# Reordered start-up: the load order on the sync queue, the slots of the V and U fills, and a fold of the FFN weight parts done in four separate stages

A Trainium2 kernel in raw Bass, reviewed for correctness before it was run.

## The reference

~~~python
import numpy as np
import jax
import jax.numpy as jnp
def _softmax(x, axis=-1):
    return jax.nn.softmax(x, axis=axis)
def _gelu(x):
    return jax.nn.gelu(x, approximate=True)
def _silu(x):
    return jax.nn.silu(x)
def _sigmoid(x):
    return jax.nn.sigmoid(x)
def _layernorm(x, axis=-1, eps=1e-05):
    m = jnp.mean(x, axis=axis, keepdims=True)
    v = jnp.var(x, axis=axis, keepdims=True)
    return (x - m) / jnp.sqrt(v + eps)
def _scatter_add(tgt, idx, src, axis=0):
    return tgt.at[idx].add(src)
def _segment_sum(src, seg, n):
    return jax.ops.segment_sum(src, seg, n)
kernel_name = 'mk_xattn_ffn_d1_seqx_r2_6088c4'
def setup_inputs(seed: int=0):
    np.random.seed(seed)
    _w = jnp.asarray
    def _rec_inputs():
        import jax
        import jax.numpy as jnp
        _rk = jax.random.key(seed)
        x = -0.0002928 + 1 * jax.random.normal(jax.random.fold_in(_rk, 1), (2, 2048, 512), jnp.float32)
        _lenS = 2048 - jax.random.randint(jax.random.fold_in(_rk, 7), (2,), 0, max(1, 2048 // 4) + 1, jnp.int32)
        _lenS2 = 128 - jax.random.randint(jax.random.fold_in(_rk, 8), (2,), 0, max(1, 128 // 4) + 1, jnp.int32)
        _ctx_1024P = jax.random.normal(jax.random.fold_in(_rk, 11), (2, 16, 512), jnp.float32)
        _ctx_1024c = jax.random.dirichlet(jax.random.fold_in(_rk, 511), 0.3 * jnp.ones((16,), jnp.float32), (2, 128))
        _ctx_1024t = jnp.einsum('bsk,bkd->bsd', _ctx_1024c, _ctx_1024P)
        _ctx_1024t = _ctx_1024t * jax.lax.rsqrt(jnp.mean(jnp.square(_ctx_1024t)) + 1e-12) * 0.953939
        ctx_1024 = -1.39393e-06 + 0.999914 * (_ctx_1024t + 0.3 * jax.random.normal(jax.random.fold_in(_rk, 611), (2, 128, 512), jnp.float32))
        _validS = jnp.arange(2048)[None, :] < _lenS[:, None]
        _validS2 = jnp.arange(128)[None, :] < _lenS2[:, None]
        _causal = jnp.tril(jnp.ones((2048, 2048), dtype=bool))
        mask_Bx1xSxS2_fk0 = jnp.where(jnp.broadcast_to(_validS2[:, None, None, :], (2, 1, 2048, 128)), 0.0, 1.0).astype(jnp.float32)
        return (x, ctx_1024, mask_Bx1xSxS2_fk0)
    x, ctx_1024, mask_Bx1xSxS2_fk0 = _rec_inputs()
    def _L0_xattn_setup():
        import jax, jax.numpy as jnp
        import numpy as np
        MODEL_SIZE = 512
        H = 16
        KEY_SIZE = MODEL_SIZE // H
        key = jax.random.key(seed)
        ks = jax.random.split(key, 12)
        B, Q, K, D = (2, 1024, 1024, MODEL_SIZE)
        s = 1.0 / np.sqrt(D)
        inp = {'decoder_output': jax.random.normal(ks[0], (B, Q, D), jnp.float32), 'encoder_output': jax.random.normal(ks[1], (B, K, D), jnp.float32), 'mask': jax.random.randint(ks[2], (B, 1, Q, K), 0, 2).astype(jnp.float32), 'wq_w': jax.random.normal(ks[3], (D, D), jnp.float32) * s, 'wq_b': jnp.zeros((D,), jnp.float32), 'wk_w': jax.random.normal(ks[4], (D, D), jnp.float32) * s, 'wk_b': jnp.zeros((D,), jnp.float32), 'wv_w': jax.random.normal(ks[5], (D, D), jnp.float32) * s, 'wv_b': jnp.zeros((D,), jnp.float32), 'wo_w': jax.random.normal(ks[6], (D, D), jnp.float32) * s, 'wo_b': jnp.zeros((D,), jnp.float32)}
        return inp
    _L0_xattn_all = _L0_xattn_setup()
    _L0_xattn_in = {k: v for k, v in _L0_xattn_all.items() if k in ('wq_w', 'wq_b', 'wk_w', 'wk_b', 'wv_w', 'wv_b', 'wo_w', 'wo_b')}
    del _L0_xattn_all
    def _L0_ffn_setup():
        import jax, jax.numpy as jnp
        import numpy as np
        B, N, D = (4, 1024, 512)
        SPARSITY = 0.01
        key = jax.random.key(seed)
        k1, k2, k3 = jax.random.split(key, 3)
        x = jax.random.normal(k1, (B, N, D), dtype=jnp.float32)
        spatial = jax.random.normal(k2, (D, D), dtype=jnp.float32) * 0.02
        freq = jnp.fft.fft(spatial, axis=-1)
        k = int(D * SPARSITY)
        mag = jnp.abs(freq)
        kth = jax.lax.top_k(mag, k)[0][:, -1:]
        w_sparse = jnp.where(mag >= kth, freq, 0.0 + 0j)
        bias = jax.random.normal(k3, (D,), dtype=jnp.float32) * 0.01
        return {'x': x, 'w_freq_real': jnp.real(w_sparse).astype(jnp.float32), 'w_freq_imag': jnp.imag(w_sparse).astype(jnp.float32), 'bias': bias}
    _L0_ffn_all = _L0_ffn_setup()
    _L0_ffn_in = {k: v for k, v in _L0_ffn_all.items() if k in ('w_freq_real', 'w_freq_imag', 'bias')}
    del _L0_ffn_all
    return {'x': x, 'ctx_1024': ctx_1024, 'mask_Bx1xSxS2_fk0': mask_Bx1xSxS2_fk0, 'L0_xattn_wq_w': _L0_xattn_in['wq_w'], 'L0_xattn_wq_b': _L0_xattn_in['wq_b'], 'L0_xattn_wk_w': _L0_xattn_in['wk_w'], 'L0_xattn_wk_b': _L0_xattn_in['wk_b'], 'L0_xattn_wv_w': _L0_xattn_in['wv_w'], 'L0_xattn_wv_b': _L0_xattn_in['wv_b'], 'L0_xattn_wo_w': _L0_xattn_in['wo_w'], 'L0_xattn_wo_b': _L0_xattn_in['wo_b'], 'L0_ffn_w_freq_real': _L0_ffn_in['w_freq_real'], 'L0_ffn_w_freq_imag': _L0_ffn_in['w_freq_imag'], 'L0_ffn_bias': _L0_ffn_in['bias']}
def reference(x, ctx_1024, mask_Bx1xSxS2_fk0, L0_xattn_wq_w, L0_xattn_wq_b, L0_xattn_wk_w, L0_xattn_wk_b, L0_xattn_wv_w, L0_xattn_wv_b, L0_xattn_wo_w, L0_xattn_wo_b, L0_ffn_w_freq_real, L0_ffn_w_freq_imag, L0_ffn_bias):
    import jax
    import jax.numpy as jnp
    def _L0_xattn_ref(decoder_output, encoder_output, mask, wq_w, wq_b, wk_w, wk_b, wv_w, wv_b, wo_w, wo_b):
        import jax, jax.numpy as jnp
        import numpy as np
        MODEL_SIZE = 512
        H = 16
        KEY_SIZE = MODEL_SIZE // H
        B, Qs, D = decoder_output.shape
        Ks = encoder_output.shape[1]
        q = decoder_output @ wq_w + wq_b
        k = encoder_output @ wk_w + wk_b
        v = encoder_output @ wv_w + wv_b
        q = q.reshape(B, Qs, H, KEY_SIZE).transpose(0, 2, 1, 3)
        k = k.reshape(B, Ks, H, KEY_SIZE).transpose(0, 2, 1, 3)
        v = v.reshape(B, Ks, H, KEY_SIZE).transpose(0, 2, 1, 3)
        score = jnp.einsum('bhqd,bhkd->bhqk', q, k) / jnp.sqrt(jnp.asarray(KEY_SIZE, (score_dtype := q.dtype)))
        score = score * mask
        score = jnp.where(score == 0, jnp.asarray(-1000000000.0, score_dtype), score)
        alignment = jax.nn.softmax(score, axis=-1)
        context = jnp.einsum('bhqk,bhkd->bhqd', alignment, v)
        context = context.transpose(0, 2, 1, 3).reshape(B, Qs, D)
        return context @ wo_w + wo_b
    def _L0_ffn_ref(x, w_freq_real, w_freq_imag, bias):
        import jax, jax.numpy as jnp
        import numpy as np
        B, N, D = (4, 1024, 512)
        SPARSITY = 0.01
        w = jax.lax.complex(w_freq_real, w_freq_imag)
        x_freq = jnp.fft.fft(x, axis=-1)
        y_freq = jnp.einsum('bnd,do->bno', x_freq, w)
        y = jnp.real(jnp.fft.ifft(y_freq, axis=-1))
        return y + bias
    x = x + _L0_xattn_ref(_layernorm(x, axis=-1), ctx_1024, mask_Bx1xSxS2_fk0, L0_xattn_wq_w, L0_xattn_wq_b, L0_xattn_wk_w, L0_xattn_wk_b, L0_xattn_wv_w, L0_xattn_wv_b, L0_xattn_wo_w, L0_xattn_wo_b)
    x = x + _L0_ffn_ref(_layernorm(x, axis=-1), L0_ffn_w_freq_real, L0_ffn_w_freq_imag, L0_ffn_bias)
    return x
_drawn_inputs = setup_inputs
def setup_inputs(seed=0):
    import zlib
    import numpy as np
    out = dict(_drawn_inputs(seed))
    spreads = {'L0_xattn_wq_b': (0.0, 0.439),
     'L0_xattn_wk_b': (0.0, 0.8),
     'L0_xattn_wv_b': (0.0, 0.1),
     'L0_xattn_wo_b': (0.0, 0.1)}
    factors = {'L0_ffn_bias': 8.0}
    for name, (base, spread) in spreads.items():
        noise = np.random.default_rng([zlib.crc32(name.encode()), seed]).standard_normal(out[name].shape)
        drawn = base * np.exp(spread * noise) if base else spread * noise
        out[name] = jnp.asarray(drawn.astype(out[name].dtype))
    for name, factor in factors.items():
        out[name] = (out[name] * factor).astype(out[name].dtype)
    return out
~~~

## The kernel before

This version passed the check below.

~~~python
from contextlib import ExitStack
import concourse.bass as bass
from concourse import mybir
ALU = mybir.AluOpType
ACT = mybir.ActivationFunctionType
AX = mybir.AxisListType
F32 = mybir.dt.float32
F32R = mybir.dt.float32r
F16 = mybir.dt.float16
D = 512
NB = 2
S = 2048
KEYS = 128
CH = 256
NC = NB * S // CH
NS = 4 * NC
V0, V1 = -13, NS + 15
NEG = 1e9
MASK_SCALE = 1e-9 / 32.0 ** 0.5
EPS = 1e-5
NX = 6
NM = 3
NZ = 3
NO = 4
def plan():
    fills, slots, held = [], {}, []
    early = {
        -10: [("CT", 0), ("CT", 1)],
        -9: [("K", 0)],
        -8: [("K", 1)],
        -7: [("V", 0), ("V", 1)],
        -3: [("U", 0)], -2: [("U", 1)], -1: [("U", 2)], 0: [("U", 3)],
        3: [("M", 0)], 4: [("M", 1)], 5: [("M", 2)], 6: [("M", 3)],
    }
    for v in range(V0, V1):
        c, r = divmod(v, 4)
        g = {
            0: [("Q", c + 1, 1), ("WO", c - 2, 0), ("XT", c + 2, 0)],
            1: [("XT", c + 2, 1), ("WO", c - 2, 1)],
            2: [("T2", c - 2, 0), ("Q", c + 2, 0), ("FF", c - 3, 1)],
            3: [("T2", c - 2, 1), ("FF", c - 2, 0)],
        }[r]
        g = [f for f in g if 0 <= f[1] < NC] + early.get(v, [])
        base = len(fills)
        fills += g
        gs = [("G", base + i) for i in range(len(g))]
        items = gs[:1]
        if 0 <= v - 2 < NS:
            items += [("PT", v - 2, 0), ("PT", v - 2, 1)]
        items += gs[1:2]
        if 0 <= v + 1 < NS:
            items += [("S", v + 1, 0), ("S", v + 1, 1)]
        if 0 <= v - 3 < NS:
            items += [("PV", v - 3)]
        items += gs[2:]
        here = [base + i for i in range(len(g))]
        late = here[-1:] if g and g[-1][0] in ("XT", "FF") else []
        slots[v] = (items, held, here[:len(here) - len(late)])
        held = late
    return fills, slots
def build(nc, x, ctx_in, mask, wq, bq, wk, bk, wv, bv, wo, bo, lparts, tables, bf, eye, out):
    fills, slots = plan()
    at = {f: n for n, f in enumerate(fills)}
    with ExitStack() as stack:
        def sem(name):
            return stack.enter_context(nc.semaphore(name))
        base = 16512
        top = nc.sbuf_usable_end
        stack.enter_context(nc.sbuf_tensor("arena", [128, (top - base) // 4 - 16], F32))
        pos = [base]
        def sb(name, shape, dt, where=None):
            n = 2 if dt == F16 else 4
            for s in shape[1:]:
                n *= s
            n = (n + 31) // 32 * 32
            a = pos[0] if where is None else where
            if where is None:
                pos[0] += n
            assert a + n <= top, (name, a + n, top)
            return nc.alloc_sbuf_tensor_at(name, shape, dt, offset=a), a
        xs, _ = sb("xs", [128, NX, 2, D], F32)
        xn, _ = sb("xn", [128, 2, D], F32)
        xth, _ = sb("xth", [128, 4, CH], F32R)
        xtl, _ = sb("xtl", [128, 4, CH], F32R)
        wqh, _ = sb("wqh", [128, 4, D], F32R)
        wql, _ = sb("wql", [128, 4, D], F32R)
        woh, _ = sb("woh", [128, 4, D], F32R)
        wol, _ = sb("wol", [128, 4, D], F32R)
        mh, _ = sb("mh", [128, 4, D], F32R)
        ml, _ = sb("ml", [128, 4, D], F32R)
        qh, _ = sb("qh", [128, 4, CH], F16)
        ql, _ = sb("ql", [128, 4, CH], F16)
        qs0, _ = sb("qs0", [128, 4, 4, CH], F16)
        qs1, a_qs1 = sb("qs1", [128, 4, 4, CH], F16)
        qs = [qs0, qs1]
        ks, _ = sb("ks", [128, 4, 4, NB, KEYS], F16)
        vs, _ = sb("vs", [128, NB, D], F32)
        ones, _ = sb("ones", [128, 128], F32)
        ident, _ = sb("ident", [128, 128], F32)
        ms, _ = sb("ms", [128, NM, 2, KEYS], F32)
        zs, a_zs = sb("zs", [128, NZ, 2, 4, KEYS], F32)
        pt, a_pt = sb("pt", [128, 2, 4, CH], F32)
        rec, _ = sb("rec", [128, 2, CH], F32)
        ch, a_ch = sb("ch", [128, 2, 4, CH], F32R)
        cl, _ = sb("cl", [128, 2, 4, CH], F32R)
        x1, _ = sb("x1", [128, NO, D], F32)
        x1n, _ = sb("x1n", [128, 2, D], F32)
        rzb, _ = sb("rzb", [128, 2, 8, 32], F32)
        cn, _ = sb("cn", [128, 2, CH], F32)
        x1h, a_x1h = sb("x1h", [128, 2, 4, 128], F32R)
        x1l, _ = sb("x1l", [128, 2, 4, 128], F32R)
        bob, _ = sb("bob", [128, D], F32)
        bfb, _ = sb("bfb", [128, D], F32)
        bqc, _ = sb("bqc", [128, 4], F32)
        bkc, _ = sb("bkc", [128, 4], F32)
        bvr, _ = sb("bvr", [1, D], F32)
        half, _ = sb("half", [128, 2], F32)
        st1, _ = sb("st1", [128, 2, 6], F32)
        ag1, _ = sb("ag1", [128, 2, 2, 2], F32)
        sm1, _ = sb("sm1", [128, 2, 3, 2], F32)
        st2, _ = sb("st2", [128, 2, 6], F32)
        ag2, _ = sb("ag2", [128, 2, 2], F32)
        sm2, _ = sb("sm2", [128, 2, 4], F32)
        nmin, _ = sb("nmin", [128, 4, 8], F32)
        nbias, _ = sb("nbias", [128, 4, 8], F32)
        zsum, _ = sb("zsum", [128, 4, 8], F32)
        rz, _ = sb("rz", [128, 4, 8], F32)
        us, a_us = sb("us", [128, 4, D], F32)
        wvs, a_wv = sb("wvs", [128, 4, D], F32)
        wks, _ = sb("wks", [128, 4, D], F32, a_zs)
        cxs, _ = sb("cxs", [128, NB, D], F32, a_zs + 8192)
        cxt, _ = sb("cxt", [128, NB, 4, KEYS], F32, a_pt)
        kh, _ = sb("kh", [128, 4, NB, KEYS], F16, a_qs1)
        kl, _ = sb("kl", [128, 4, NB, KEYS], F16, a_qs1 + 2048)
        lp, _ = sb("lp", [128, 16, 512], F32, a_ch)
        assert a_ch + 32768 == a_x1h
        tb, _ = sb("tb", [128, 4, D], F32, a_x1h)
        wqs, _ = sb("wqs", [128, 4, D], F32, a_us)
        wos, _ = sb("wos", [128, 4, D], F32, a_wv)
        bank = [stack.enter_context(nc.psum_tensor(f"bank{i}", [128, 512], F32)) for i in range(8)]
        A, PB, CX, G = bank[0:2], bank[2:4], bank[4], bank[5:8]
        d_x = [sem(f"d_x{i}") for i in range(NX)]
        d_m = [sem(f"d_m{i}") for i in range(NM)]
        d_q = [sem(f"d_q{i}") for i in range(2)]
        d_o = [sem(f"d_o{i}") for i in range(NO)]
        d_eye, d_cx, d_wq, d_wk, d_wv, d_wo = (sem(f"d_{n}") for n in ("eye", "cx", "wq", "wk", "wv", "wo"))
        d_b, d_lp, d_tb, d_ks = (sem(f"d_{n}") for n in ("b", "lp", "tb", "ks"))
        g_done, sc_done, pt_done, pv_done = (sem(n) for n in ("g_done", "sc_done", "pt_done", "pv_done"))
        g_hi, ex_done, pt_copied, ch_done = (sem(n) for n in ("g_hi", "ex_done", "pt_copied", "ch_done"))
        w_hi, rc_done = sem("w_hi"), sem("rc_done")
        g_free, tt_done, eq_done, mn_done = (sem(n) for n in ("g_free", "tt_done", "eq_done", "mn_done"))
        rz_done, cn_done, s1_done, a1_done, s2_done, a2_done, w_lo = (
            sem(n) for n in ("rz_done", "cn_done", "s1_done", "a1_done", "s2_done", "a2_done", "w_lo"))
        p_const, p_ms, p_nb, p_cl, p_n1, p_xb, p_n2, p_x1b, p_sm, p_l, p_rz = (
            sem(n) for n in ("p_const", "p_ms", "p_nb", "p_cl", "p_n1", "p_xb", "p_n2", "p_x1b", "p_sm", "p_l", "p_rz"))
        hi_count = {}
        for n, f in enumerate(fills):
            if f[0] in ("XT", "Q", "T2", "M", "K"):
                hi_count[n] = len(hi_count) + 1
        def tile_of(c, t):
            return 2 * c + t
        x_d = x.rearrange("b (c t p) d -> p (b c) t d", t=2, p=128)
        m_d = mask.rearrange("b o (c t p) k -> p (b o c) t k", t=2, p=128)
        o_d = out.rearrange("b (n p) d -> p (b n) d", p=128)
        def w_view(w):
            return w.rearrange("(k p) n -> p k n", p=128)
        block = stack.enter_context(nc.Block())
        @block.sync
        def _(sp):
            def load_x(c):
                if c >= NX:
                    sp.wait_ge(g_free, at["WO", c - NX, 1] + 1)
                sp.dma_start(xs[:, c % NX], x_d[:, c]).then_inc(d_x[c % NX], 16)
            def load_mask(c):
                if c >= NM:
                    sp.wait_ge(tt_done, 2 * (4 * (c - NM) + 3) + 2)
                sp.dma_start(ms[:, c % NM], m_d[:, c]).then_inc(d_m[c % NM], 16)
            def stack_q(c):
                sp.wait_ge(g_free, at["Q", c, 1] + 1)
                if c == 1:
                    sp.wait_ge(d_ks, 12 * 16)
                if c >= 2:
                    sp.wait_ge(sc_done, 2 * (4 * (c - 2) + 3) + 2)
                for j in range(4):
                    for k, src in enumerate((qh, ql, qh)):
                        sp.dma_start(qs[c % 2][32 * k:32 * k + 32, :, j, :],
                                     src[32 * j:32 * j + 32, :, :]).then_inc(d_q[c % 2], 16)
            def store(c, t):
                n = tile_of(c, t)
                sp.wait_ge(g_free, at["FF", c, t] + 1)
                sp.dma_start(o_d[:, n], x1[:, n % NO, :]).then_inc(d_o[n % NO], 16)
            load_x(0)
            sp.dma_start(ident[:], eye).then_inc(d_eye, 16)
            sp.dma_start(cxs[:], ctx_in.rearrange("b k d -> k b d")).then_inc(d_cx, 16)
            sp.dma_start(wks[:], w_view(wk)).then_inc(d_wk, 16)
            sp.dma_start(wqs[:], w_view(wq)).then_inc(d_wq, 16)
            sp.dma_start(bqc[:], bq).then_inc(d_b, 16)
            sp.dma_start(bkc[:], bk).then_inc(d_b, 16)
            sp.dma_start(bvr[:], bv.rearrange("(o n) -> o n", o=1)).then_inc(d_b, 16)
            sp.dma_start(bob[:], bo.rearrange("(o n) -> o n", o=1).broadcast_to([128, D])).then_inc(d_b, 16)
            sp.dma_start(bfb[:], bf.rearrange("(o n) -> o n", o=1).broadcast_to([128, D])).then_inc(d_b, 16)
            sp.dma_start(wvs[:], w_view(wv)).then_inc(d_wv, 16)
            load_x(1)
            load_mask(0)
            for i in range(4):
                sp.dma_start(lp[:, 4 * i:4 * i + 4, :], lparts[:, 4 * i:4 * i + 4, :]).then_inc(d_lp, 16)
            sp.dma_start(tb[:], tables).then_inc(d_tb, 16)
            load_x(2)
            sp.wait_ge(g_free, at["K", 1] + 1)
            for j in range(4):
                for k, src in enumerate((kh, kh, kl)):
                    sp.dma_start(ks[32 * k:32 * k + 32, :, j, :, :].rearrange("p g b k -> p g (b k)"),
                                 src[32 * j:32 * j + 32].rearrange("p g b k -> p g (b k)")).then_inc(d_ks, 16)
            sp.wait_ge(g_done, at["V", 1] + 1)
            sp.dma_start(wos[:], w_view(wo)).then_inc(d_wo, 16)
            for v in range(V0, V1):
                c, r = divmod(v, 4)
                if r == 1 and 0 <= c + 1 < NC:
                    stack_q(c + 1)
                if r == 2 and 3 <= c + 4 < NC:
                    load_x(c + 4)
                if r == 0 and 1 <= c + 1 < NC:
                    load_mask(c + 1)
                if r == 0 and 0 <= c - 3 < NC:
                    store(c - 3, 0)
                if r == 3 and 0 <= c - 3 < NC:
                    store(c - 3, 1)
            for i in range(NO):
                sp.wait_ge(d_o[i], 16 * len(range(i, 2 * NC, NO)))
        @block.tensor
        def _(pe):
            def split_mm(o, pairs):
                mm = []
                for (h, l), (m, n) in pairs:
                    mm += [(h, m), (h, n), (l, m)]
                for i, (a, b) in enumerate(mm):
                    last = pe.matmul(o, a, b, start=(i == 0), stop=(i == len(mm) - 1))
                return last
            def full_mm(o, pairs):
                for i, (a, b) in enumerate(pairs):
                    last = pe.matmul(o, a, b, start=(i == 0), stop=(i == len(pairs) - 1))
                return last
            def fill(n):
                kind, c, *rest = fills[n]
                f = rest[0] if rest else 0
                o = G[n % 3]
                if n >= 3:
                    pe.wait_ge(g_free, n - 2)
                if kind == "CT":
                    if c == 0:
                        pe.wait_ge(d_eye, 16)
                        pe.wait_ge(d_cx, 16)
                    for k in range(4):
                        last = pe.transpose(o[:, 128 * k:128 * k + 128], cxs[:, c, 128 * k:128 * k + 128], ident[:])
                elif kind == "K":
                    pe.wait_ge(d_wk, 16)
                    pe.wait_ge(g_free, at["CT", 1] + 1)
                    for i in range(2):
                        g = 2 * c + i
                        last = full_mm(o[:, 256 * i:256 * i + 256],
                                       [(wks[:, k, 128 * g:128 * g + 128], cxt[:, :, k, :]) for k in range(4)])
                elif kind == "V":
                    pe.wait_ge(d_wv, 16)
                    pe.wait_ge(d_b, 5 * 16)
                    pe.wait_ge(p_const, 1)
                    last = full_mm(o[:], [(cxt[:, c, k, :], wvs[:, k, :]) for k in range(4)]
                                   + [(ones[0:1, :], bvr[:])])
                elif kind == "U":
                    pe.wait_ge(p_l, 12)
                    pe.wait_ge(d_tb, 16)
                    u, dt = divmod(c, 2)
                    pairs = []
                    for part in range(2):
                        for k in range(2):
                            lhs = lp[:, 4 * (2 * u + part), 256 * k + 128 * dt:256 * k + 128 * dt + 128]
                            pairs.append((lhs, tb[:, 2 * part + k, :]))
                    last = full_mm(o[:], pairs)
                elif kind == "M":
                    pe.wait_ge(g_free, at["U", 3] + 1)
                    last = full_mm(o[:], [(us[:, k, 128 * c:128 * c + 128], tb[:, k, :]) for k in range(4)])
                elif kind == "XT":
                    pe.wait_ge(p_n1, 2 * c + 2)
                    for i in range(2):
                        for t in range(2):
                            a = 256 * i + 128 * t
                            k = 2 * f + i
                            last = pe.transpose(o[:, a:a + 128], xn[:, t, 128 * k:128 * k + 128], ident[:])
                elif kind == "Q":
                    pe.wait_ge(w_lo, 1)
                    pe.wait_ge(g_free, at["XT", c, 1] + 1)
                    for i in range(2):
                        g = slice(128 * (2 * f + i), 128 * (2 * f + i) + 128)
                        last = split_mm(o[:, 256 * i:256 * i + 256],
                                        [((wqh[:, k, g], wql[:, k, g]), (xth[:, k, :], xtl[:, k, :]))
                                         for k in range(4)])
                elif kind == "WO":
                    pe.wait_ge(w_lo, 2)
                    pe.wait_ge(ch_done, 4 * c + 4)
                    pe.wait_ge(p_cl, 4 * c + 4)
                    g = slice(128 * f, 128 * f + 128)
                    last = split_mm(o[:], [((ch[:, c % 2, k, g], cl[:, c % 2, k, g]), (woh[:, k, :], wol[:, k, :]))
                                           for k in range(4)])
                elif kind == "T2":
                    pe.wait_ge(p_n2, tile_of(c, f) + 1)
                    for k in range(4):
                        last = pe.transpose(o[:, 128 * k:128 * k + 128], x1n[:, f, 128 * k:128 * k + 128], ident[:])
                elif kind == "FF":
                    pe.wait_ge(g_free, max(at["T2", c, f], at["M", 3]) + 1)
                    last = split_mm(o[:], [((x1h[:, f, k, :], x1l[:, f, k, :]), (mh[:, k, :], ml[:, k, :]))
                                           for k in range(4)])
                last.then_inc(g_done, 1)
            def scores(s, t):
                n = 2 * s + t
                c, g = divmod(s, 4)
                if s == 0:
                    pe.wait_ge(d_ks, 12 * 16)
                if g == 0:
                    pe.wait_ge(d_q[c % 2], 12 * 16 * (c // 2 + 1))
                if n >= 2:
                    pe.wait_ge(tt_done, n - 1)
                for j in range(4):
                    last = pe.matmul(A[n % 2][:, 128 * j:128 * j + 128], qs[c % 2][0:96, g, j, 128 * t:128 * t + 128],
                                     ks[0:96, g, j, c // (NC // NB), :], start=True, stop=True)
                last.then_inc(sc_done, 1)
            def turn(s, f):
                n = 2 * s + f
                pe.wait_ge(ex_done, s + 1)
                if n >= 2:
                    pe.wait_ge(pt_copied, n - 1)
                for i in range(2):
                    for t in range(2):
                        a = 256 * i + 128 * t
                        last = pe.transpose(PB[f][:, a:a + 128], zs[:, s % NZ, t, 2 * f + i, :], ident[:])
                last.then_inc(pt_done, 1)
            def weigh(s):
                c, g = divmod(s, 4)
                b = c // (NC // NB)
                pe.wait_ge(pt_copied, 2 * s + 2)
                if s >= 1:
                    pe.wait_ge(cn_done, s)
                else:
                    pe.wait_ge(g_free, at["V", 1] + 1)
                pe.wait_ge(p_rz, s + 1)
                for t in range(2):
                    pe.transpose(CX[:, 256 + 128 * t:384 + 128 * t],
                                 rzb[:, s % 2, 4 * t:4 * t + 4, :], ident[:])
                for j in range(4):
                    h = 32 * (4 * g + j)
                    last = pe.matmul(CX[32 * j:32 * j + 32, 0:256], vs[:, b, h:h + 32],
                                     pt[:, s % 2, j, :], start=True, stop=True)
                last.then_inc(pv_done, 1)
            for v in range(V0, V1):
                for item in slots[v][0]:
                    if item[0] == "S":
                        scores(*item[1:])
                    elif item[0] == "G":
                        fill(item[1])
                    elif item[0] == "PT":
                        turn(*item[1:])
                    else:
                        weigh(item[1])
        @block.scalar
        def _(act):
            def hi(n):
                if n not in hi_count:
                    return
                kind, c, *rest = fills[n]
                f = rest[0] if rest else 0
                src = G[n % 3]
                act.wait_ge(g_done, n + 1)
                if kind == "XT":
                    last = act.copy(xth[:, 2 * f:2 * f + 2, :], src[:])
                elif kind == "T2":
                    last = act.copy(x1h[:, f, :, :], src[:])
                elif kind == "M":
                    last = act.copy(mh[:, c, :], src[:])
                elif kind == "K":
                    if c == 0:
                        act.wait_ge(d_b, 5 * 16)
                    for i in range(2):
                        g = 2 * c + i
                        last = act.activation(kh[:, g], src[:, 256 * i:256 * i + 256].rearrange(
                            "p (b k) -> p b k", b=NB), ACT.Identity, bias=bkc[:, g:g + 1])
                elif kind == "Q":
                    if f == 0 and c >= 1:
                        act.wait_ge(d_q[(c - 1) % 2], 12 * 16 * ((c - 1) // 2 + 1))
                    for i in range(2):
                        g = 2 * f + i
                        last = act.activation(qh[:, g, :], src[:, 256 * i:256 * i + 256], ACT.Identity,
                                              bias=bqc[:, g:g + 1])
                last.then_inc(g_hi, 1)
            def exps(s, t):
                if t == 0:
                    act.wait_ge(p_nb, s + 1)
                for j in range(4):
                    z = zs[:, s % NZ, t, j, :]
                    i = 4 * t + j
                    last = act.activation(z, z, ACT.Exp, bias=nbias[:, s % 4, i:i + 1], scale=-NEG,
                                          accum_out=zsum[:, s % 4, i:i + 1])
                if t == 1:
                    last.then_inc(ex_done, 1)
            def copy_pt(s, f):
                act.wait_ge(pt_done, 2 * s + f + 1)
                if f == 0 and s >= 2:
                    act.wait_ge(pv_done, s - 1)
                act.copy(pt[:, s % 2, 2 * f:2 * f + 2, :], PB[f][:]).then_inc(pt_copied, 1)
            def copy_rec(s):
                act.wait_ge(pv_done, s + 1)
                act.copy(rec[:, s % 2, :], CX[:, 256:512]).then_inc(rc_done, 1)
            def ctx_hi(s):
                c, g = divmod(s, 4)
                act.wait_ge(cn_done, s + 1)
                if g == 0 and c >= 2:
                    act.wait_ge(g_done, at["WO", c - 2, 1] + 1)
                act.copy(ch[:, c % 2, g, :], cn[:, s % 2, :]).then_inc(ch_done, 1)
            for v in range(V0, V1):
                held, g = slots[v][1:]
                if v == -9:
                    act.wait_ge(d_wq, 16)
                    act.copy(wqh[:], wqs[:]).then_inc(w_hi, 1)
                if v == 1:
                    act.wait_ge(d_wo, 16)
                    act.copy(woh[:], wos[:]).then_inc(w_hi, 1)
                if 0 <= v - 4 < NS:
                    copy_rec(v - 4)
                for n in held:
                    hi(n)
                if 0 <= v - 1 < NS:
                    exps(v - 1, 0)
                for n in g[:1]:
                    hi(n)
                if 0 <= v - 2 < NS:
                    copy_pt(v - 2, 0)
                    copy_pt(v - 2, 1)
                if 0 <= v - 1 < NS:
                    exps(v - 1, 1)
                if 0 <= v - 4 < NS:
                    ctx_hi(v - 4)
                for n in g[1:]:
                    hi(n)
        @block.vector
        def _(dve):
            def lo(n):
                kind, c, *rest = fills[n]
                f = rest[0] if rest else 0
                src = G[n % 3]
                if n in hi_count:
                    dve.wait_ge(g_hi, hi_count[n])
                else:
                    dve.wait_ge(g_done, n + 1)
                if kind == "CT":
                    last = dve.tensor_copy(cxt[:, c], src[:].rearrange("p (k n) -> p k n", k=4))
                elif kind == "V":
                    last = dve.tensor_copy(vs[:, c, :], src[:])
                elif kind == "U":
                    last = dve.tensor_scalar(us[:, c, :], src[:], 1.0 / D, None, ALU.mult)
                elif kind == "M":
                    last = dve.tensor_tensor(ml[:, c, :], src[:], mh[:, c, :].bitcast(F32), ALU.subtract)
                elif kind == "XT":
                    last = dve.tensor_tensor(xtl[:, 2 * f:2 * f + 2, :],
                                             src[:].rearrange("p (k n) -> p k n", k=2),
                                             xth[:, 2 * f:2 * f + 2, :].bitcast(F32), ALU.subtract)
                elif kind == "T2":
                    last = dve.tensor_tensor(x1l[:, f, :, :], src[:].rearrange("p (k n) -> p k n", k=4),
                                             x1h[:, f, :, :].bitcast(F32), ALU.subtract)
                elif kind == "K":
                    for i in range(2):
                        g = 2 * c + i
                        last = dve.scalar_tensor_tensor(
                            out=kl[:, g], in0=src[:, 256 * i:256 * i + 256].rearrange("p (b k) -> p b k", b=NB),
                            scalar=bkc[:, g:g + 1], in1=kh[:, g], op0=ALU.add, op1=ALU.subtract)
                elif kind == "Q":
                    for i in range(2):
                        g = 2 * f + i
                        last = dve.scalar_tensor_tensor(
                            out=ql[:, g, :], in0=src[:, 256 * i:256 * i + 256], scalar=bqc[:, g:g + 1],
                            in1=qh[:, g, :], op0=ALU.add, op1=ALU.subtract)
                elif kind == "WO":
                    n1 = tile_of(c, f)
                    dve.wait_ge(p_xb, n1 + 1)
                    if n1 >= NO:
                        dve.wait_ge(d_o[n1 % NO], 16 * (n1 // NO))
                    last = dve.tensor_tensor(x1[:, n1 % NO, :], src[:], xs[:, c % NX, f, :], ALU.add)
                elif kind == "FF":
                    n1 = tile_of(c, f)
                    dve.wait_ge(p_x1b, n1 + 1)
                    last = dve.tensor_tensor(x1[:, n1 % NO, :], src[:], x1[:, n1 % NO, :], ALU.add)
                last.then_inc(g_free, 1)
            def mask_mul(s, t):
                n = 2 * s + t
                c = s // 4
                dve.wait_ge(sc_done, n + 1)
                dve.wait_ge(p_ms, c + 1)
                if t == 0 and s >= NZ:
                    dve.wait_ge(pt_done, 2 * (s - NZ) + 2)
                dve.tensor_tensor(zs[:, s % NZ, t], A[n % 2][:].rearrange("p (h k) -> p h k", h=4),
                                  ms[:, c % NM, t, :].unsqueeze(1).broadcast_to([128, 4, KEYS]),
                                  ALU.mult).then_inc(tt_done, 1)
            def zero_to_neg(s):
                z = zs[:, s % NZ].rearrange("p t h k -> p (t h k)")
                dve.wait_ge(tt_done, 2 * s + 2)
                dve.scalar_tensor_tensor(out=z, in0=z, scalar=0.0, in1=z, op0=ALU.is_equal,
                                         op1=ALU.subtract).then_inc(eq_done, 1)
            def least(s):
                dve.wait_ge(eq_done, s + 1)
                dve.tensor_reduce(nmin[:, s % 4, :], zs[:, s % NZ].rearrange("p t h k -> p (t h) k"),
                                  AX.X, ALU.min).then_inc(mn_done, 1)
            def recip(s):
                dve.wait_ge(ex_done, s + 1)
                dve.reciprocal(rz[:, s % 4, :], zsum[:, s % 4, :]).then_inc(rz_done, 1)
            def ctx_norm(s):
                dve.wait_ge(rc_done, s + 1)
                if s >= 2:
                    dve.wait_ge(p_cl, s - 1)
                dve.tensor_tensor(cn[:, s % 2, :], CX[:, 0:256], rec[:, s % 2, :], ALU.mult).then_inc(cn_done, 1)
            def stats1(c, t):
                n = tile_of(c, t)
                if t == 0:
                    dve.wait_ge(d_x[c % NX], 16 * (c // NX + 1))
                    if c >= 2:
                        dve.wait_ge(p_n1, 2 * (c - 2) + 2)
                dve.bn_stats(st1[:, t, :], xs[:, c % NX, t, :]).then_inc(s1_done, 1)
            def mean1(c, t):
                n = tile_of(c, t)
                dve.wait_ge(s1_done, n + 1)
                dve.bn_aggr(ag1[:, c % 2, t, :], st1[:, t, :]).then_inc(a1_done, 1)
            def stats2(c, t):
                n = tile_of(c, t)
                dve.wait_ge(g_free, at["WO", c, t] + 1)
                if n >= 2:
                    dve.wait_ge(p_n2, n - 1)
                dve.bn_stats(st2[:, t, :], x1[:, n % NO, :]).then_inc(s2_done, 1)
            def mean2(c, t):
                n = tile_of(c, t)
                dve.wait_ge(s2_done, n + 1)
                dve.bn_aggr(ag2[:, t, :], st2[:, t, :]).then_inc(a2_done, 1)
            for v in range(V0, V1):
                c, r = divmod(v, 4)
                held, g = slots[v][1:]
                if v == -9:
                    dve.wait_ge(w_hi, 1)
                    dve.tensor_tensor(wql[:], wqs[:], wqh[:].bitcast(F32), ALU.subtract).then_inc(w_lo, 1)
                if v == 1:
                    dve.wait_ge(w_hi, 2)
                    dve.tensor_tensor(wol[:], wos[:], woh[:].bitcast(F32), ALU.subtract).then_inc(w_lo, 1)
                if 0 <= v < NS:
                    mask_mul(v, 0)
                    mask_mul(v, 1)
                for n in held:
                    lo(n)
                if 0 <= v < NS:
                    zero_to_neg(v)
                if 0 <= v - 4 < NS:
                    ctx_norm(v - 4)
                for n in g[:1]:
                    lo(n)
                if 0 <= v < NS:
                    least(v)
                for n in g[1:]:
                    lo(n)
                tasks = []
                if r == 3 and 0 <= c + 4 < NC:
                    tasks.append((stats1, mean1, c + 4, 0))
                if r == 2 and 0 <= c + 3 < NC:
                    tasks.append((stats1, mean1, c + 3, 1))
                if r == 0 and 0 <= c - 2 < NC:
                    tasks.append((stats2, mean2, c - 2, 0))
                if r == 1 and 0 <= c - 2 < NC:
                    tasks.append((stats2, mean2, c - 2, 1))
                for stats, _, *ct in tasks:
                    stats(*ct)
                if 0 <= v - 2 < NS:
                    recip(v - 2)
                for _, mean, *ct in tasks:
                    mean(*ct)
        @block.gpsimd
        def _(pool):
            small = [0]
            def step(ins):
                small[0] += 1
                ins.then_inc(p_sm, 1)
                pool.wait_ge(p_sm, small[0])
            def norm1(c):
                pool.wait_ge(a1_done, 2 * c + 2)
                a, m = ag1[:, c % 2], sm1[:, c % 2]
                step(pool.tensor_scalar(m[:, 0, :], a[:, :, 1], EPS, None, ALU.add))
                step(pool.tensor_tensor(m[:, 1, :], m[:, 0, :], half[:], ALU.pow))
                step(pool.tensor_scalar(m[:, 2, :], a[:, :, 0], -1.0, None, ALU.mult))
                if c >= 1:
                    pool.wait_ge(g_done, at["XT", c - 1, 1] + 1)
                for t in range(2):
                    pool.tensor_scalar(xn[:, t, :], xs[:, c % NX, t, :], m[:, 2, t:t + 1], m[:, 1, t:t + 1],
                                       ALU.add, ALU.mult).then_inc(p_n1, 1)
            def add_bo(c, t):
                if c == 0 and t == 0:
                    pool.wait_ge(d_b, 5 * 16)
                pool.wait_ge(p_n1, 2 * c + t + 1)
                z = xs[:, c % NX, t, :]
                pool.tensor_tensor(z, z, bob[:], ALU.add).then_inc(p_xb, 1)
            def norm2(c, t):
                n = tile_of(c, t)
                pool.wait_ge(a2_done, n + 1)
                m = sm2[:, t]
                step(pool.tensor_scalar(m[:, 0:1], ag2[:, t, 1:2], EPS, None, ALU.add))
                step(pool.tensor_tensor(m[:, 1:2], m[:, 0:1], half[:, 0:1], ALU.pow))
                step(pool.tensor_scalar(m[:, 2:3], ag2[:, t, 0:1], -1.0, None, ALU.mult))
                if n >= 2:
                    pool.wait_ge(g_done, at["T2", c - 1, t] + 1)
                z = x1[:, n % NO, :]
                pool.tensor_scalar(x1n[:, t, :], z, m[:, 2:3], m[:, 1:2], ALU.add, ALU.mult).then_inc(p_n2, 1)
                pool.wait_ge(p_n2, n + 1)
                pool.tensor_tensor(z, z, bfb[:], ALU.add).then_inc(p_x1b, 1)
            def scale_mask(c):
                pool.wait_ge(d_m[c % NM], 16 * (c // NM + 1))
                z = ms[:, c % NM]
                pool.tensor_scalar(z, z, MASK_SCALE, None, ALU.mult).then_inc(p_ms, 1)
            def bias(s):
                pool.wait_ge(mn_done, s + 1)
                if s >= 4:
                    pool.wait_ge(ex_done, s - 3)
                pool.tensor_scalar(nbias[:, s % 4, :], nmin[:, s % 4, :], NEG, None, ALU.mult).then_inc(p_nb, 1)
            def spread(s):
                pool.wait_ge(rz_done, s + 1)
                if s >= 2:
                    pool.wait_ge(pv_done, s - 1)
                pool.tensor_copy(rzb[:, s % 2], rz[:, s % 4, :].unsqueeze(2).broadcast_to([128, 8, 32])).then_inc(p_rz, 1)
            def ctx_lo(s):
                c, g = divmod(s, 4)
                pool.wait_ge(ch_done, s + 1)
                pool.tensor_tensor(cl[:, c % 2, g, :], cn[:, s % 2, :], ch[:, c % 2, g, :].bitcast(F32),
                                   ALU.subtract).then_inc(p_cl, 1)
            def fold():
                n = [0]
                def op(i, j, o):
                    n[0] += 1
                    pool.tensor_tensor(lp[:, i, :], lp[:, i, :], lp[:, j, :], o).then_inc(p_l, 1)
                    pool.wait_ge(p_l, n[0])
                pool.wait_ge(d_lp, 4 * 16)
                for q, (o1, o2) in enumerate(((ALU.add, ALU.add), (ALU.subtract, ALU.add),
                                              (ALU.add, ALU.subtract), (ALU.subtract, ALU.subtract))):
                    op(4 * q, 4 * q + 1, o1)
                    op(4 * q + 2, 4 * q + 3, o1)
                    op(4 * q, 4 * q + 2, o2)
            pool.memset(ones[:], 1.0).then_inc(p_const, 1)
            pool.memset(half[:], -0.5).then_inc(p_const, 1)
            pool.wait_ge(p_const, 2)
            for v in range(V0, V1):
                c, r = divmod(v, 4)
                if v == -7:
                    fold()
                if 0 <= v - 3 < NS:
                    spread(v - 3)
                if r == 1 and 0 <= c - 2 < NC:
                    norm2(c - 2, 0)
                if r == 2 and 0 <= c - 2 < NC:
                    norm2(c - 2, 1)
                if r == 3 and 0 <= c + 3 < NC:
                    norm1(c + 3)
                if 0 <= v < NS:
                    bias(v)
                if 0 <= v - 4 < NS:
                    ctx_lo(v - 4)
                if r == 2 and 0 <= c + 1 < NC:
                    scale_mask(c + 1)
                if r == 3 and 0 <= c + 3 < NC:
                    add_bo(c + 3, 0)
                if r == 0 and 0 <= c + 2 < NC:
                    add_bo(c + 2, 1)
def host_layout(wr, wi):
    import numpy as np
    n = D // 2
    k = np.arange(n)
    p, q = k, (D - k) % D
    z = np.zeros((n, n), wr.dtype)
    def four(m):
        return [m[np.ix_(p, p)].copy(), m[np.ix_(q, p)].copy(), m[np.ix_(p, q)].copy(), m[np.ix_(q, q)].copy()]
    l1 = four(wr)
    a, b, c, d = four(wi)
    a[0], b[0], c[0], d[0] = wr[n, p], z[0], wr[n, q], z[0]
    l2 = [a, b, c, d]
    c, d, a, b = four(wi)
    a[:, 0], b[:, 0], c[:, 0], d[:, 0] = wr[p, n], wr[q, n], z[0], z[0]
    l3 = [a, b, c, d]
    a, b, c, d = four(wr)
    a[0], b[0], c[0], d[0] = wi[n, q], wi[n, p], z[0], z[0]
    a[:, 0], b[:, 0], c[:, 0], d[:, 0] = wi[p, n], wi[q, n], z[0], z[0]
    a[0, 0], b[0, 0] = wr[n, n], z[0, 0]
    l4 = [a, b, c, d]
    parts = np.stack([m.reshape(2, 128, n).transpose(1, 0, 2).reshape(128, 2 * n) for m in l1 + l2 + l3 + l4], 1)
    return np.ascontiguousarray(parts)
def dft_tables():
    import numpy as np
    n = D // 2
    kj = np.outer(np.arange(n), np.arange(D)) % D
    c, s = np.cos(2 * np.pi * kj / D), np.sin(2 * np.pi * kj / D)
    c[0] = 0.5
    s[0] = 1.0 - 2.0 * (np.arange(D) % 2)
    t = np.concatenate([c, s]).astype(np.float32).reshape(4, 128, D).transpose(1, 0, 2)
    return np.ascontiguousarray(t)
def kernel(x, ctx_1024, mask_Bx1xSxS2_fk0, L0_xattn_wq_w, L0_xattn_wq_b, L0_xattn_wk_w, L0_xattn_wk_b,
           L0_xattn_wv_w, L0_xattn_wv_b, L0_xattn_wo_w, L0_xattn_wo_b, L0_ffn_w_freq_real,
           L0_ffn_w_freq_imag, L0_ffn_bias):
    import numpy as np
    import concourse.bacc as bacc
    from concourse.bass_utils import run_bass_kernel_spmd
    nc = bacc.Bacc("TRN2", target_bir_lowering=False, num_devices=1)
    arrays = {
        "in_x": x, "in_ctx": ctx_1024, "in_mask": mask_Bx1xSxS2_fk0,
        "in_wq": L0_xattn_wq_w, "in_bq": L0_xattn_wq_b, "in_wk": L0_xattn_wk_w, "in_bk": L0_xattn_wk_b,
        "in_wv": L0_xattn_wv_w, "in_bv": L0_xattn_wv_b, "in_wo": L0_xattn_wo_w, "in_bo": L0_xattn_wo_b,
        "in_lparts": host_layout(np.asarray(L0_ffn_w_freq_real), np.asarray(L0_ffn_w_freq_imag)),
        "in_tables": dft_tables(), "in_bf": L0_ffn_bias, "in_eye": np.eye(128, dtype=np.float32),
    }
    for n in ("in_bq", "in_bk"):
        arrays[n] = np.asarray(arrays[n]).reshape(4, 128).T
    arrays = {n: np.ascontiguousarray(a) for n, a in arrays.items()}
    args = [nc.dram_tensor(n, a.shape, mybir.dt.from_np(a.dtype), kind="ExternalInput").ap()
            for n, a in arrays.items()]
    args.append(nc.dram_tensor("out_0", (NB, S, D), F32, kind="ExternalOutput").ap())
    build(nc, *args)
    r = run_bass_kernel_spmd(nc, [arrays], core_ids=[0])
    return r.results[0]["out_0"]
~~~

## The change

The change shortens the start of the kernel by loading first what the first fills need: context, identity and the key weights. The large FFN parts and the DFT tables move behind the key stacking. The V fills move to slots -4 and -3 and the U fills to slots 0 to 2. The fold becomes four calls, each starting as soon as its own quarter of `lp` has arrived, and the first two U fills wait only for the first two quarters. The splits of the query and output weights move later to match.

~~~diff
--- before.py
+++ after.py
@@ -27,10 +27,10 @@
     early = {
         -10: [("CT", 0), ("CT", 1)],
         -9: [("K", 0)],
         -8: [("K", 1)],
-        -7: [("V", 0), ("V", 1)],
-        -3: [("U", 0)], -2: [("U", 1)], -1: [("U", 2)], 0: [("U", 3)],
+        -4: [("V", 0)], -3: [("V", 1)],
+        0: [("U", 0)], 1: [("U", 1)], 2: [("U", 2), ("U", 3)],
         3: [("M", 0)], 4: [("M", 1)], 5: [("M", 2)], 6: [("M", 3)],
     }
     for v in range(V0, V1):
         c, r = divmod(v, 4)
@@ -188,36 +188,42 @@
             def store(c, t):
                 n = tile_of(c, t)
                 sp.wait_ge(g_free, at["FF", c, t] + 1)
                 sp.dma_start(o_d[:, n], x1[:, n % NO, :]).then_inc(d_o[n % NO], 16)
+            def load_parts(i):
+                sp.dma_start(lp[:, 4 * i:4 * i + 4, :], lparts[:, 4 * i:4 * i + 4, :]).then_inc(d_lp, 16)
+            sp.dma_start(cxs[:], ctx_in.rearrange("b k d -> k b d")).then_inc(d_cx, 16)
+            sp.dma_start(ident[:], eye).then_inc(d_eye, 16)
+            sp.dma_start(wks[:], w_view(wk)).then_inc(d_wk, 16)
             load_x(0)
-            sp.dma_start(ident[:], eye).then_inc(d_eye, 16)
-            sp.dma_start(cxs[:], ctx_in.rearrange("b k d -> k b d")).then_inc(d_cx, 16)
-            sp.dma_start(wks[:], w_view(wk)).then_inc(d_wk, 16)
-            sp.dma_start(wqs[:], w_view(wq)).then_inc(d_wq, 16)
             sp.dma_start(bqc[:], bq).then_inc(d_b, 16)
             sp.dma_start(bkc[:], bk).then_inc(d_b, 16)
             sp.dma_start(bvr[:], bv.rearrange("(o n) -> o n", o=1)).then_inc(d_b, 16)
             sp.dma_start(bob[:], bo.rearrange("(o n) -> o n", o=1).broadcast_to([128, D])).then_inc(d_b, 16)
             sp.dma_start(bfb[:], bf.rearrange("(o n) -> o n", o=1).broadcast_to([128, D])).then_inc(d_b, 16)
+            sp.dma_start(wqs[:], w_view(wq)).then_inc(d_wq, 16)
+            load_x(1)
             sp.dma_start(wvs[:], w_view(wv)).then_inc(d_wv, 16)
-            load_x(1)
             load_mask(0)
-            for i in range(4):
-                sp.dma_start(lp[:, 4 * i:4 * i + 4, :], lparts[:, 4 * i:4 * i + 4, :]).then_inc(d_lp, 16)
-            sp.dma_start(tb[:], tables).then_inc(d_tb, 16)
             load_x(2)
             sp.wait_ge(g_free, at["K", 1] + 1)
             for j in range(4):
                 for k, src in enumerate((kh, kh, kl)):
                     sp.dma_start(ks[32 * k:32 * k + 32, :, j, :, :].rearrange("p g b k -> p g (b k)"),
                                  src[32 * j:32 * j + 32].rearrange("p g b k -> p g (b k)")).then_inc(d_ks, 16)
-            sp.wait_ge(g_done, at["V", 1] + 1)
-            sp.dma_start(wos[:], w_view(wo)).then_inc(d_wo, 16)
+            for i in range(2):
+                load_parts(i)
             for v in range(V0, V1):
                 c, r = divmod(v, 4)
                 if r == 1 and 0 <= c + 1 < NC:
                     stack_q(c + 1)
+                if v == -3:
+                    sp.dma_start(tb[:], tables).then_inc(d_tb, 16)
+                    load_parts(2)
+                    load_parts(3)
+                if v == 0:
+                    sp.wait_ge(g_done, at["V", 1] + 1)
+                    sp.dma_start(wos[:], w_view(wo)).then_inc(d_wo, 16)
                 if r == 2 and 3 <= c + 4 < NC:
                     load_x(c + 4)
                 if r == 0 and 1 <= c + 1 < NC:
                     load_mask(c + 1)
@@ -265,9 +271,9 @@
                     pe.wait_ge(p_const, 1)
                     last = full_mm(o[:], [(cxt[:, c, k, :], wvs[:, k, :]) for k in range(4)]
                                    + [(ones[0:1, :], bvr[:])])
                 elif kind == "U":
-                    pe.wait_ge(p_l, 12)
+                    pe.wait_ge(p_l, 6 if c < 2 else 12)
                     pe.wait_ge(d_tb, 16)
                     u, dt = divmod(c, 2)
                     pairs = []
                     for part in range(2):
@@ -414,12 +420,12 @@
                     act.wait_ge(g_done, at["WO", c - 2, 1] + 1)
                 act.copy(ch[:, c % 2, g, :], cn[:, s % 2, :]).then_inc(ch_done, 1)
             for v in range(V0, V1):
                 held, g = slots[v][1:]
-                if v == -9:
+                if v == -7:
                     act.wait_ge(d_wq, 16)
                     act.copy(wqh[:], wqs[:]).then_inc(w_hi, 1)
-                if v == 1:
+                if v == 5:
                     act.wait_ge(d_wo, 16)
                     act.copy(woh[:], wos[:]).then_inc(w_hi, 1)
                 if 0 <= v - 4 < NS:
                     copy_rec(v - 4)
@@ -536,12 +542,12 @@
                 dve.bn_aggr(ag2[:, t, :], st2[:, t, :]).then_inc(a2_done, 1)
             for v in range(V0, V1):
                 c, r = divmod(v, 4)
                 held, g = slots[v][1:]
-                if v == -9:
+                if v == -7:
                     dve.wait_ge(w_hi, 1)
                     dve.tensor_tensor(wql[:], wqs[:], wqh[:].bitcast(F32), ALU.subtract).then_inc(w_lo, 1)
-                if v == 1:
+                if v == 5:
                     dve.wait_ge(w_hi, 2)
                     dve.tensor_tensor(wol[:], wos[:], woh[:].bitcast(F32), ALU.subtract).then_inc(w_lo, 1)
                 if 0 <= v < NS:
                     mask_mul(v, 0)
@@ -628,27 +634,22 @@
                 c, g = divmod(s, 4)
                 pool.wait_ge(ch_done, s + 1)
                 pool.tensor_tensor(cl[:, c % 2, g, :], cn[:, s % 2, :], ch[:, c % 2, g, :].bitcast(F32),
                                    ALU.subtract).then_inc(p_cl, 1)
-            def fold():
-                n = [0]
-                def op(i, j, o):
-                    n[0] += 1
-                    pool.tensor_tensor(lp[:, i, :], lp[:, i, :], lp[:, j, :], o).then_inc(p_l, 1)
-                    pool.wait_ge(p_l, n[0])
-                pool.wait_ge(d_lp, 4 * 16)
-                for q, (o1, o2) in enumerate(((ALU.add, ALU.add), (ALU.subtract, ALU.add),
-                                              (ALU.add, ALU.subtract), (ALU.subtract, ALU.subtract))):
-                    op(4 * q, 4 * q + 1, o1)
-                    op(4 * q + 2, 4 * q + 3, o1)
-                    op(4 * q, 4 * q + 2, o2)
+            def fold(q):
+                o1, o2 = ((ALU.add, ALU.add), (ALU.subtract, ALU.add),
+                          (ALU.add, ALU.subtract), (ALU.subtract, ALU.subtract))[q]
+                pool.wait_ge(d_lp, 16 * (q + 1))
+                for i, (a, b, o) in enumerate(((0, 1, o1), (2, 3, o1), (0, 2, o2))):
+                    if i == 2:
+                        pool.wait_ge(p_l, 3 * q + 2)
+                    a, b = 4 * q + a, 4 * q + b
+                    pool.tensor_tensor(lp[:, a, :], lp[:, a, :], lp[:, b, :], o).then_inc(p_l, 1)
             pool.memset(ones[:], 1.0).then_inc(p_const, 1)
             pool.memset(half[:], -0.5).then_inc(p_const, 1)
             pool.wait_ge(p_const, 2)
             for v in range(V0, V1):
                 c, r = divmod(v, 4)
-                if v == -7:
-                    fold()
                 if 0 <= v - 3 < NS:
                     spread(v - 3)
                 if r == 1 and 0 <= c - 2 < NC:
                     norm2(c - 2, 0)
@@ -665,8 +666,10 @@
                 if r == 3 and 0 <= c + 3 < NC:
                     add_bo(c + 3, 0)
                 if r == 0 and 0 <= c + 2 < NC:
                     add_bo(c + 2, 1)
+                for q in {-3: [0], -2: [1], 0: [2], 1: [3]}.get(v, []):
+                    fold(q)
 def host_layout(wr, wi):
     import numpy as np
     n = D // 2
     k = np.arange(n)
~~~

## The check

The check is the build for the chip, then a run in the instruction-level simulator with its race detector on. The run must end, and the outputs must be finite and agree with the reference within bounds. The ways it can end:

A. it passes
B. a data race: two accesses to the same memory (SBUF, PSUM or DRAM) that nothing orders, a PSUM bank conflict among them
C. a semaphore race: a wait that different increments can meet, or an increment or clear that is not ordered with a wait and can change what the wait sees
D. deadlock or hang: instructions wait on each other for ever, whether the build finds the cycle, the simulator stops, or the run times out
E. NaN or inf turns up in an output or on the way
F. wrong values: finite, but they differ from the reference by more than the check allows
G. a read of memory that was never written or still holds another tile's data, or an access out of bounds
H. the build refuses the kernel: no space, an operand or instruction that the hardware rules do not allow, or a check of the builder such as low-precision accumulation
I. the chip stops the program with an error

## The review, before the run

**Load semaphores, the riskiest part.** Before, the fold waited once for `d_lp` at 4 * 16, the full total, so it did not matter which transfer raised the count. Now `fold(q)` does `pool.wait_ge(d_lp, 16 * (q + 1))`, while `load_parts` gives all four transfers the same `d_lp`.

On the sync queue, `for i in range(2): load_parts(i)` issues parts 0 and 1 with nothing between them. At slot -3, parts 2 and 3 follow after `stack_q(0)`. That call waits on `g_free` for Q(0,1), not on any `d_lp` value or on the fold.
- The wait for 16 can be met by increments of part 0, part 1 or a mixture.
- The wait for 32 can be met with parts 2 and 3 contributing.
- The wait for 48 can be met by part 3 in place of part 2.
- Only the wait for 64 is unambiguous.

The Trainium skill's page "DMA: Bandwidth & Descriptors" says a transfer's sixteen increments come from engines that finish independently. It also says two transfers in flight on one semaphore can satisfy an intermediate threshold before the earlier one has landed. Being on one issuing queue does not cure this.

The other load semaphores in this kernel avoid the pattern. `d_b` is read at 5 * 16 and `d_ks` at 12 * 16. `d_x`, `d_m`, `d_q` and `d_o` are split per slot, and each slot's next load comes after its previous wait.

**`p_l`.** All increments come from Pool in program order. Each fold's third operation waits for `3 * q + 2`, which covers its two inputs. U0 and U1 read `lp[0]` and `lp[4]`, covered by 6. U2 and U3 read `lp[8]` and `lp[12]`, covered by 12. Safe.

**Overlays of `lp`.** Parts 0–3 are `ch`, 4–7 `cl`, 8–11 `x1`, 12–13 `x1n`, 14 `rzb` and 15 `cn`.
- `ch`, `cl` and `cn` are first written behind `pv_done` of weigh(0), in PE slot 3. That is after U3 in slot 2. Safe.
- `x1` and `x1n` come later, behind WO. Safe.
- `rzb` is the tight one. `spread(0)` waits only for `rz_done` 1, and the last fold operation, which reads `lp[14]`, is no longer waited for on Pool. But recip(0) follows lo(U2) and lo(U3) in DVE slot 2. Those need PE's U2, which waits for `p_l` 12. Ordered.

**Other overlays.**
- `tb` over `x1h`/`x1l`: M3 is in slot 6 and the first T2 in slot 10. Safe.
- `us` over `wqs`: Q(0,0) waits for `w_lo` 1 well before U0. Safe.
- `wos` over `wvs`: the sync queue still waits for `g_done` of V1. Safe.
- `cxt` under `pt`: V1 is in slot -3 and the first pt copy in slot 2. Safe.
- `kh`/`kl` under `qs1`: `stack_q(1)` still waits for all of `d_ks`. Safe.

**Fill order and PSUM.** Fills still rotate over three banks with `g_free` at n - 2. In slots -4, -3, 0, 1 and 2 the last fill is V or U, so nothing is held. XT(0,1) in slot -7 is now held, and ACT, DVE and PE agree on its order. The held path already existed.

**Deadlock.** U0 in slot 0 needs Pool slots -3 and -2 and the sync queue at slot -3. `stack_q(0)` needs Q(0,1) in slot -4. Q needs `w_lo` from slot -7, and `wqs` is issued before the sync queue's wait for K1. U2 in slot 2 needs fold(3), at the end of Pool slot 1, behind bias(1) and least(1). DVE reaches those without U2. `wol` in slot 5 precedes WO in slot 8. No cycle.

**Numerics and build.** The arithmetic, operand shapes and allocations are unchanged. Fold operand pairs and operators match the old list for each quarter.

Least trust: the staged `d_lp` waits. The remaining doubt is whether the detector treats transfers on one queue as completing in order. If it does, nothing else found here fails.

A 0.23, B 0.06, C 0.65, D 0.02, E 0.01, F 0.01, G 0.01, H 0.01, I 0.00

Forecast: C

## The result

The version failed with a semaphore race.

~~~text
SemaphoreRace: Pool (I-8051) waits for semaphore $122 d_lp >= 16, which can be met by SP (I-136) (incremented it to 16) and also by SP (I-137) (incremented it to 32): on hardware the wait may pass after either.
~~~

## The repair

A later version passed the same check. Against the failing version:

~~~diff
--- before.py
+++ after.py
@@ -144,7 +144,8 @@
         d_q = [sem(f"d_q{i}") for i in range(2)]
         d_o = [sem(f"d_o{i}") for i in range(NO)]
         d_eye, d_cx, d_wq, d_wk, d_wv, d_wo = (sem(f"d_{n}") for n in ("eye", "cx", "wq", "wk", "wv", "wo"))
-        d_b, d_lp, d_tb, d_ks = (sem(f"d_{n}") for n in ("b", "lp", "tb", "ks"))
+        d_b, d_tb, d_ks = (sem(f"d_{n}") for n in ("b", "tb", "ks"))
+        d_lp = [sem(f"d_lp{i}") for i in range(4)]
         g_done, sc_done, pt_done, pv_done = (sem(n) for n in ("g_done", "sc_done", "pt_done", "pv_done"))
         g_hi, ex_done, pt_copied, ch_done = (sem(n) for n in ("g_hi", "ex_done", "pt_copied", "ch_done"))
         w_hi, rc_done = sem("w_hi"), sem("rc_done")
@@ -190,7 +191,7 @@
                 sp.wait_ge(g_free, at["FF", c, t] + 1)
                 sp.dma_start(o_d[:, n], x1[:, n % NO, :]).then_inc(d_o[n % NO], 16)
             def load_parts(i):
-                sp.dma_start(lp[:, 4 * i:4 * i + 4, :], lparts[:, 4 * i:4 * i + 4, :]).then_inc(d_lp, 16)
+                sp.dma_start(lp[:, 4 * i:4 * i + 4, :], lparts[:, 4 * i:4 * i + 4, :]).then_inc(d_lp[i], 16)
             sp.dma_start(cxs[:], ctx_in.rearrange("b k d -> k b d")).then_inc(d_cx, 16)
             sp.dma_start(ident[:], eye).then_inc(d_eye, 16)
             sp.dma_start(wks[:], w_view(wk)).then_inc(d_wk, 16)
@@ -638,7 +639,7 @@
             def fold(q):
                 o1, o2 = ((ALU.add, ALU.add), (ALU.subtract, ALU.add),
                           (ALU.add, ALU.subtract), (ALU.subtract, ALU.subtract))[q]
-                pool.wait_ge(d_lp, 16 * (q + 1))
+                pool.wait_ge(d_lp[q], 16)
                 for i, (a, b, o) in enumerate(((0, 1, o1), (2, 3, o1), (0, 2, o2))):
                     if i == 2:
                         pool.wait_ge(p_l, 3 * q + 2)
~~~

## Why

**The fault.** Four transfers raise one semaphore, and a consumer waits for partial counts of it. The producer is `load_parts(i)`, which ends in `.then_inc(d_lp, 16)` for every `i`. The consumer is `fold(q)`, which starts with `pool.wait_ge(d_lp, 16 * (q + 1))` and then reads quarter `q` of `lp`.

**How the message comes about.** The first two transfers are issued by `for i in range(2):` / `load_parts(i)`, with no wait between them. Both can be in flight at once.
- The tool names two SP instructions. One "incremented it to 16" (I-136) and the next raised it to 32 (I-137). In issue order these are `load_parts(0)` and `load_parts(1)`.
- The Pool wait at `d_lp >= 16` is the one in `fold(0)`, since 16 * (0 + 1) = 16. It is meant to say that quarter 0 has landed.
- Nothing makes part 1 wait for part 0 or for the fold. Increments from part 1 can therefore supply some of the 16, so the count does not identify which bytes have arrived.

By the code, the waits at 32 and 48 have the same defect. Parts 2 and 3 are issued at slot -3 after `tb`, and no wait on the sync queue ties them to `fold(0)` or `fold(1)`. Only the wait at 64 is exact, because 4 * 16 is everything that `d_lp` ever receives. The run reports only the wait at 16, so whether the tool would also refuse 32 or 48 was not seen.

**Why the earlier version passed.** The old `fold()` waited once with `pool.wait_ge(d_lp, 4 * 16)`. That is the full total, so the order in which the four transfers finished did not matter. Splitting the wait into stages, while leaving the semaphore shared, is what created the race.

**The repair.** Three edits work together, and each is needed.
- `d_lp = [sem(f"d_lp{i}") for i in range(4)]` makes one semaphore per quarter.
- `.then_inc(d_lp[i], 16)` ties each transfer to its own semaphore.
- `pool.wait_ge(d_lp[q], 16)` waits for the whole count of that one transfer.

Each semaphore now receives exactly 16 in the whole kernel, from one DMA, and is waited for at 16. No other increment can meet the wait. This cures the fault: `fold(q)` is ordered after all of quarter `q`, and the four loads may still overlap and finish in any order. The early start that the change wanted is kept.

**What has nothing to do with it.** The repair leaves the rest of the change as it was, and the repaired version passed. The new slots of V and U, the load order, the later `wqh`/`woh` splits and `pe.wait_ge(p_l, 6 if c < 2 else 12)` are therefore not the cause. `p_l` may use partial counts because all of its increments come from Pool instructions that the review takes in program order. The passing run raised no objection to it.

**What the evidence does not settle.** The message shows that the wait is ambiguous. It does not show that stale data was read in the simulation, nor what values the failing version would have produced.

## On a chip

Yes, harm is possible: `fold(0)` could combine parts of `lp` that have not all landed, and a late DMA write could then replace an already folded sum, giving wrong FFN weights with no error. This rests on the Trainium skill's page "DMA: Bandwidth & Descriptors", which says that two DMAs in flight on one semaphore can fill an intermediate count before the first has landed and reports stale reads from this on trn2. This kernel was not run on a chip.

## The review in hindsight

The review was right, and its forecast C matched. The deciding step was to set `pool.wait_ge(d_lp, 16 * (q + 1))` beside the one `d_lp` shared by all four transfers, and to ask which increments could supply each count. It predicted the exact wait that the tool reported: "The wait for 16 can be met by increments of part 0, part 1 or a mixture."

It also compared the other load semaphores and found that `d_b` and `d_ks` are read only at their totals. That separated the faulty use from the harmless sharing elsewhere in the kernel. It further checked that `stack_q(0)` gives no ordering between the transfers and the fold.

The remaining doubt, whether the detector treats transfers on one queue as completing in order, is answered by this run. I-136 and I-137 both come from SP, and the wait was still refused.

## What to carry to other kernels

When one wait for the total of several DMAs is split into waits for partial counts, list every transfer that can raise that semaphore before each wait passes. If a later transfer can be in flight at that moment, and nothing makes it wait for the earlier ones or for that wait, the partial count does not say which data has landed, even when all transfers come from one queue. The repair here gave each separately awaited transfer its own semaphore and waited for its whole 16; the version before the change waited only for the full total of all four.
